# A change to a kernel

A Trainium2 kernel in raw Bass. Each change is traced through the code before it is run; then its result is given, and at the end why.

## The inputs

From the reference program:

~~~python
kernel_name = 'mk_conv_attn_hybrid_d2_conv_nchw256_r4_55dfe7'
~~~

The reference program's inputs, by name, type and shape:

~~~text
x: float32 [32, 64, 56, 56]
L0_conv_weight: float32 [64, 64, 3, 3]
L1_attn_W_q: float32 [64, 32]
L1_attn_W_k: float32 [64, 32]
L1_attn_W_v: float32 [64, 32]
L1_attn_W_o: float32 [32, 64]
L1_attn_b_o: float32 [64]
L1_ffn_Wr: float32 [64, 8]
L1_ffn_br: float32 [8]
L1_ffn_W1: float32 [8, 64, 64]
L1_ffn_b1: float32 [8, 64]
L1_ffn_g1: float32 [8, 64]
L1_ffn_be1: float32 [8, 64]
L1_ffn_m1: float32 [8, 64]
L1_ffn_v1: float32 [8, 64]
L1_ffn_W2: float32 [8, 64, 64]
L1_ffn_b2: float32 [8, 64]
L1_ffn_g2: float32 [8, 64]
L1_ffn_be2: float32 [8, 64]
L1_ffn_m2: float32 [8, 64]
L1_ffn_v2: float32 [8, 64]
L1_ffn_Wo: float32 [8, 64, 64]
L1_ffn_bo: float32 [8, 64]
~~~

## The kernel

This version passes the check below. Parts that the changes do not touch are left out, as marked.

~~~python
import numpy as np
import concourse.bass as bass
from concourse import mybir
from contextlib import ExitStack
F32, F32R = mybir.dt.float32, mybir.dt.float32r
ALU, ACT, AX = mybir.AluOpType, mybir.ActivationFunctionType, mybir.AxisListType
P = 128
C = 64
HW = 56
PAIRS = HW // 2
HALF = PAIRS * HW
S = 2 * HALF
U = 32
HID, EXP = 64, 8
EP = EXP // 2
CH = 4
CW = HALF // CH
CP = PAIRS // CH
QC = 8
QW = HALF // QC
KB = -(-S // P)
# ... lines 22 to 24 left out
KS = 3 * U
MR = 4
# ... lines 27 to 29 left out
RB = -(-HALF // P)
# ... lines 31 to 43 left out
CONV_AT, NORMS_AT, STATS_AT = 3, 10, 85
def timeline(lag):
    order = []
    for c in range(QC):
        for k in range(0, KB, 2):
            order.append((c * STEPS + k, "attend", "score", (c, k)))
            if k + 1 < KB:
                order.append((c * STEPS + k + 1, "attend", "score", (c, k + 1)))
            order.append((c * STEPS + k + VALUE_AFTER, "attend", "value", (c, k)))
        end, stage = ((c + 1) * STEPS, "attend") if c + 1 < QC else (0, "norms")
        order.append((end + 1.5, stage, "gather", (c,)))
        order.append((end + PROJECT_AT + lag, stage, "project", (c,)))
        order += [(end + PROJECT_AT + 1 + DIVIDE_STEP * n + lag, stage, "divide", (c, n)) for n in range(4)]
# ... lines 57 to 64 stand in the diff
    order += [(at + 1, "normalize", "moments", ()), (at + 5 + lag, "normalize", "pair", ()), (at + 8 + lag, "normalize", "shift", ())]
    order += [(at + 12 + 4 * r + lag, "normalize", "pad", (r,)) for r in range(CH)]
    at = CONV_AT
    for kind, q in (("conv", 0), ("mean", 0), ("conv", 1), ("var", 0), ("mean", 1), ("conv", 2), ("var", 1), ("mean", 2),
                    ("conv", 3), ("var", 2), ("mean", 3), ("var", 3)):
        order.append((at + lag, "prepare", kind, (q,)))
        if kind == "var":
            order += [(at + 7 + PROJ_STEP * n, "prepare", "proj", (q, n)) for n in range(4)]
        at += PIECE_STEP
    order += [(at + 5 + 3 * n + lag, "prepare", "values", (n,)) for n in range(2)]
# ... lines 75 to 85 left out
    return sorted(order, key=lambda entry: entry[0])
def rows_needed(c):
    return -(-(c + 1) * 2 * QW // (P * MR))
class Place:
    def __init__(self, slot, use, after):
        self.slot, self.use, self.after = slot, use, after
    def m(self, n):
        return n if self.slot is None else self.slot.count(N_M, N_M0 + n)
    def bank(self):
# ... lines 95 to 98 left out
    def count(self, per, n):
        return self.c * per + n if self.t is None else self.t * (2 * per) + (self.c * per + n)
    def number(self):
        return self.c if self.t is None else self.t * 2 + self.c
def wait(engine, semaphore, value):
    if not isinstance(value, int) or value > 0:
        engine.wait_ge(semaphore, value)
def wait_apart(engine, semaphore, value, passed):
    wait(engine, semaphore, value)
    engine.sem_inc(passed, 1)
ACT_LAG = 0.8
def walk(engine, images, lag, step):
    order = timeline(lag)
    def slot(normalize, prepare, attend, norms):
        stages = {"normalize": normalize, "prepare": prepare, "attend": attend, "norms": norms}
        uses, after = {}, {}
        for _, stage, kind, args in order:
# ... lines 116 to 123 left out
        at = attend if attend is not None else norms
        for _, stage, kind, args in order:
# ... lines 126 to 131 left out
    loops = (images - 4) // 2
    with engine.Fori(0, loops) as t:
        for j in range(2):
            slot(Image(j + 3, t), Image(j + 2, t), Image(j + 1, t), Image(j, t))
    slot(Image(images - 1), Image(images - 2), Image(images - 3), Image(images - 4))
# ... lines 137 to 143 stand in the diff
    with ctx:
        def sb(name, shape, dt=F32):
            return ctx.enter_context(nc.sbuf_tensor(name, shape, dt))
        def sem(name):
            return ctx.enter_context(nc.semaphore(name))
# ... lines 149 to 166 left out
        base = sb("base", [P, 2, HALF])
# ... lines 168 to 171 left out
        neg_max = sb("neg_max", [P, KS + NMR * MR], F32R)
        probs = sb("probs", [P, 4, 2 * QW])
        osb = sb("osb", [P, 2, 2 * QW])
        rden, onorm = sb("rden", [P, QW]), sb("onorm", [P, QW])
# ... lines 176 to 182 stand in the diff
        signs_ready, conv_turned, fills_done = sem("signs_ready"), sem("conv_turned"), sem("fills_done")
        x_loaded, xpk_loaded = sem("x_loaded"), sem("xpk_loaded")
        dve_chain, pool_chain, dve_passed, pool_passed = sem("dve_chain"), sem("pool_chain"), sem("dve_passed"), sem("pool_passed")
        moments_ready, pair_done, gvar_ready, gln_ready, gs_ready, gb_ready = (
            sem(n) for n in ("moments_ready", "pair_done", "gvar_ready", "gln_ready", "gs_ready", "gb_ready"))
        pad_hi, pad_lo = sem("pad_hi"), sem("pad_lo")
        conv_done, tres_ready, mean_done, cent_ready, sq_ready, var_done, rln_ready, rstd_ready, xn_ready, base_ready = (
            sem(n) for n in ("conv_done", "tres_ready", "mean_done", "cent_ready", "sq_ready", "var_done", "rln_ready", "rstd_ready", "xn_ready", "base_ready"))
        m_done, part_hi, m_used = sem("m_done"), sem("part_hi"), sem("m_used")
# ... lines 192 to 200 stand in the diff
            return tile[part, (n - 2) * HALF + q * CW:(n - 2) * HALF + (q + 1) * CW]
        def piece(tile, q):
            return tile[:, q * CW:(q + 1) * CW]
        with nc.Block() as block1:
            @block1.sync
            def _(sp):
                def load(dst, src):
                    sp.dma_start(dst, src).then_inc(loaded_w, 16)
                sp.dma_start(conv_raw[:], conv_w.rearrange("o i a b -> o i (a b)")).then_inc(conv_loaded, 16)
# ... lines 210 to 212 left out
                for h in range(2):
                    rows = slice(h * C, (h + 1) * C)
# ... lines 215 to 219 left out
                sp.wait_ge(fills_done, 1)
                load(wo_st[0:U, :], w_o)
                load(wo_st[C:C + U, :], w_o)
                def fetch(image):
                    n = image.number()
                    if image.c or image.t is not None:
                        sp.wait_ge(pad_hi, image.count(CH, 0))
                        sp.wait_ge(pad_lo, image.count(CH, 0))
                        sp.wait_ge(tres_ready, image.count(CH, 0))
                    src = x_flat[bass.ds(n, 1)].rearrange("i c n -> (i c) n")
                    for h in range(2):
                        sp.dma_start(xin[h * C:(h + 1) * C, :], src).then_inc(x_loaded, 16)
                    for h in range(2):
                        sp.dma_start(xpk[h * C:(h + 1) * C, :].rearrange("c (r w) -> c r w", w=HW),
                                     x_rows[bass.ds(n, 1), h].rearrange("i c r w -> (i c) r w")).then_inc(xpk_loaded, 16)
                def store(image):
                    n, par = image.number(), image.parity
                    def to(dram):
# ... lines 238 to 247 stand in the diff
                store(Image(0))
                fetch(Image(3))
                store(Image(1))
                loops = (images - 4) // 2
                with sp.Fori(0, loops) as t:
                    for j in range(2):
                        fetch(Image(4 + j, t))
                        store(Image(2 + j, t))
# ... lines 256 to 263 stand in the diff
                gp.memset(den_st[:], 0.0)
                gp.memset(pad[:].bitcast(F32), 0.0)
                gp.memset(conv_st[:].bitcast(F32), 0.0)
                gp.memset(eps5[:], 1e-5)
                gp.memset(neg_max[:].bitcast(F32), 0.0)
                gp.memset(feat[:], 0.0)
                gp.memset(probs[:], 0.0)
                for j in range(2):
# ... lines 272 to 275 left out
                    last = gp.memset(vs[j][:, :, U:U + 1], 1.0)
                last.then_inc(fills_done, 1)
                gp.wait_ge(fills_done, 3)
                def step(stage, kind, im, place, *a):
                    if kind == "pad":
                        r, = a
                        rows = slice(r * HW // CH, (r + 1) * HW // CH)
                        cols = slice(r * S // CH, (r + 1) * S // CH)
                        wait_apart(gp, pad_hi, im.count(CH, r + 1), pool_passed)
                        gp.tensor_scalar(xin[:, cols], xin[:, cols], gs[:, 0:1], gb[:, 0:1], ALU.mult, ALU.add).then_inc(pool_chain, 1)
                        gp.wait_ge(pool_chain, im.count(CH, 1 + r))
                        inner = pad[C:P, 1 + rows.start:1 + rows.stop, 1:1 + HW]
                        gp.tensor_tensor(inner, xin[C:P, cols].rearrange("c (h w) -> c h w", w=HW), inner.bitcast(F32), ALU.subtract).then_inc(pad_lo, 1)
                        gp.wait_ge(pad_lo, im.count(CH, r + 1))
                    elif (stage, kind) == ("prepare", "var"):
                        q, = a
                        gp.wait_ge(rstd_ready, im.count(CH, q + 1))
                        gp.tensor_tensor(piece(xn, q), piece(xn, q), rstd[:, q % 2, :], ALU.mult).then_inc(xn_ready, 1)
                        gp.wait_ge(xn_ready, im.count(CH, q + 1))
                        gp.tensor_tensor(piece(base[:, im.parity, :], q), piece(tres, q), piece(xn, q), ALU.add).then_inc(base_ready, 1)
                    elif (stage, kind) == ("norms", "var"):
                        q, = a
                        gp.wait_ge(rstd2_ready, im.count(CH, q + 1))
# ... lines 299 to 308 stand in the diff
                v = nc.vector
                dve.wait_ge(fills_done, 2)
                v.memset(den_st[U:U + 1, :], 1.0)
                v.memset(den_st[C + U:C + U + 1, :], 1.0)
                for j in range(2):
                    v.memset(ks[j][KS:KS + 1, 0:S].bitcast(F32), 1.0)
                    last = v.memset(vs[j][C:P, KB - 1, :], 0.0)
                last.then_inc(fills_done, 1)
# ... lines 317 to 321 left out
                for h in range(2):
                    last = v.tensor_tensor(conv_sign[:, :, h, :], by_tap, conv_neg[:].rearrange("o i t -> o t i"), ALU.subtract)
                last.then_inc(signs_ready, 1)
                dve.wait_ge(loaded_w, 16 * (3 + 2 * 10 + 2))
                v.tensor_copy(ident_r[:], ident[:]).then_inc(setup, 1)
# ... lines 327 to 331 left out
                def step(stage, kind, im, place, *a):
                    par = im.parity
                    if kind == "max":
                        b, m = a
                        dve.wait_ge(m_done, place.m(place.use + 1))
                        v.tensor_reduce(part_max[:, b, m:m + 1], m_bank[place.bank()][:, 0:MW], AX.X, ALU.max).then_inc(m_used, 1)
# ... lines 338 to 376 left out
                    elif stage == "prepare":
# ... lines 378 to 383 left out
                        elif kind == "mean":
                            q, = a
                            dve.wait_ge(mean_done, im.count(CH, q + 1))
                            v.tensor_tensor(piece(xn, q), piece(tres, q), x0[:, 0:CW], ALU.subtract).then_inc(cent_ready, 1)
                        elif kind == "proj":
                            q, n = a
                            which = (qs, ks)[n // 2][par]
                            part = slice(U, 2 * U) if n < 2 else slice(2 * U, 3 * U)
                            dst, src = proj_cols(which, part, q, n), m_bank[place.bank()][part, 0:CW]
                            if n < 2:
                                src = src.rearrange("p (c i) -> p c i", i=QW)
                            dve.wait_ge(part_hi, im.count(4 * CH, 4 * q + n + 1))
                            v.tensor_tensor(dst, src, dst.bitcast(F32), ALU.subtract).then_inc(m_used, 1)
                    elif kind == "project":
                        c, = a
                        dve.wait_ge(proj_done, im.count(QC, c + 1))
                        if c == 0 and im.c:
                            wait(dve, t2_stored, im.count(16, -16))
                    elif kind == "divide":
                        c, n = a
                        cols = slice(c * QW, (c + 1) * QW)
                        if n < 2:
                            half = slice(n * QW // 2, (n + 1) * QW // 2)
                            v.reciprocal(rden[:, half], x1[:, QW + half.start:QW + half.stop]).then_inc(t2_ready, 1)
                            return
                        dve.wait_ge(t2_ready, im.count(4 * QC, 4 * c + n))
                        if n == 2:
                            v.tensor_tensor(onorm[:], x1[:, 0:QW], rden[:], ALU.mult).then_inc(t2_ready, 1)
                        else:
                            v.scalar_tensor_tensor(t2[:, par, cols], onorm[:], bo_col[:, 0:1], base[:, par, cols], ALU.add, ALU.add).then_inc(t2_ready, 1)
# ... lines 414 to 420 stand in the diff
            @block1.scalar
            def _(act):
                s = nc.scalar
                act.preload_act_table_set("natural_log_exp_and_others")
                act.wait_ge(fills_done, 3)
                def step(stage, kind, im, place, *a):
                    par = im.parity
                    if stage == "normalize":
                        if kind == "pair":
                            act.wait_ge(gvar_ready, im.count(1, 1))
                            s.activation(gln[:, 0:1], gvar[:, 0:1], ACT.Ln, bias=eps5[:]).then_inc(gln_ready, 1)
                            act.wait_ge(gln_ready, im.count(1, 1))
                            s.activation(gs[:, 0:1], gln[:, 0:1], ACT.Exp, scale=-0.5).then_inc(gs_ready, 1)
                        elif kind == "pad":
                            r, = a
                            if r == 0:
                                act.wait_ge(gb_ready, im.count(1, 1))
                                wait(act, conv_done, im.count(CH, 0))
                            rows = slice(1 + r * HW // CH, 1 + (r + 1) * HW // CH)
                            cols = slice(r * S // CH, (r + 1) * S // CH)
                            s.activation(pad[:, rows, 1:1 + HW], xin[:, cols].rearrange("c (h w) -> c h w", w=HW), ACT.Identity,
                                         bias=gb[:, 0:1], scale=gs[:, 0:1]).then_inc(pad_hi, 1)
                    elif stage == "prepare":
                        if kind == "mean":
                            q, = a
                            act.wait_ge(cent_ready, im.count(CH, q + 1))
                            s.activation(sq[:, q % 2, :], piece(xn, q), ACT.Square).then_inc(sq_ready, 1)
                        elif kind == "var":
# ... lines 449 to 452 left out
                            s.activation(rstd[:, q % 2, :], rstd[:, q % 2, :], ACT.Exp, scale=-0.5).then_inc(rstd_ready, 1)
                        elif kind == "proj":
                            q, n = a
                            src = m_bank[place.bank()][0:KS, 0:CW]
                            if n < 2:
                                src = src.rearrange("p (c i) -> p c i", i=QW)
                            act.wait_ge(m_done, place.m(place.use + 1))
                            s.activation(proj_cols((qs, ks)[n // 2][par], slice(0, KS), q, n), src, ACT.Copy).then_inc(part_hi, 1)
                        elif kind == "values":
                            n, = a
                            act.wait_ge(v_done, im.count(2, n + 1))
                            b0, b1 = (0, 13) if n == 0 else (13, KB - 1)
                            last = s.activation(vs[par][:, b0:b1, 0:U], x0[:, 0:(b1 - b0) * U].rearrange("p (b u) -> p b u", u=U), ACT.Copy)
                            if n == 1:
                                last = s.activation(vs[par][0:S - b1 * P, b1, 0:U], x0[0:S - b1 * P, (b1 - b0) * U:(b1 - b0 + 1) * U], ACT.Copy)
                            last.then_inc(v_ready, 1)
                    elif kind == "score":
# ... lines 470 to 472 left out
                        s.activation(probs[:, n % 4, :], s_bank[n % 3][:, 0:2 * QW], ACT.Exp, scale=SCALE).then_inc(p_ready, 1)
                    elif kind == "gather":
                        c, = a
                        act.wait_ge(o_done, im.count(QC, c + 1))
                        s.activation(osb[:, c % 2, :], o_bank[:, 0:2 * QW], ACT.Copy).then_inc(o_saved, 1)
                    elif stage == "norms" and kind != "divide":
                        q, = a
                        if kind == "mean":
# ... lines 481 to 495 stand in the diff
                mm = nc.tensor.matmul
                pe.wait_ge(loaded_w, 16 * (3 + 2 * 10 + 2))
                pe.wait_ge(signs_ready, 1)
                for tap in range(9):
                    if tap >= 2:
                        pe.wait_ge(weights_ready, tap - 1)
                    mm(m_bank[tap % 2][:, 0:C], conv_sign[:, tap, :, :].rearrange("o h i -> o (h i)"), ident[0:C, 0:C], start=True, stop=True).then_inc(conv_turned, 1)
                pe.wait_ge(weights_ready, 9)
                pe.wait_ge(setup, 1)
                def step(stage, kind, im, place, *a):
                    par = im.parity
                    if kind == "max":
# ... lines 508 to 510 left out
                        wait(pe, m_used, place.m(place.use - 1))
                        mm(m_bank[place.bank()][:, 0:MW], qs[par][0:KS, b * P:(b + 1) * P], ks[par][0:KS, m * MW:(m + 1) * MW], start=True, stop=True).then_inc(m_done, 1)
                    elif kind == "row":
                        r, = a
                        pe.wait_ge(negmax_ready, im.count(2 * NMR, 2 * r + 2))
                        wait(pe, m_used, place.m(place.use - 1))
                        for b in range(r * MR, min((r + 1) * MR, KB)):
                            last = mm(m_bank[place.bank()][0:KS + 1, b % MR * P:(b % MR + 1) * P], neg_max[:, b:b + KS + 1], ident_r[:], start=True, stop=True)
                        last.then_inc(m_done, 1)
                    elif kind == "score":
                        c, k = a
                        if k == 0:
                            wait(pe, m_used, place.m(place.after))
# ... lines 524 to 527 left out
                    elif kind == "value":
# ... lines 529 to 532 left out
                        for h in range(2):
                            half = slice(h * C, (h + 1) * C)
                            if k + 1 < KB:
                                mm(o_bank[half, 0:2 * QW], vs[par][:, k + h, :], probs[:, (c * KB + k + h) % 4, :], start=k == 0, stop=False)
                            else:
                                last = mm(o_bank[half, h * QW:(h + 1) * QW], vs[par][:, k, :], probs[:, (c * KB + k) % 4, h * QW:(h + 1) * QW], start=False, stop=True)
                        if k + 1 == KB:
                            last.then_inc(o_done, 1)
                    elif kind == "project":
# ... lines 542 to 547 left out
                        for n, weights in enumerate((wo_st, den_st)):
                            for h in range(2):
                                last = mm(x1[h * C:(h + 1) * C, n * QW:(n + 1) * QW], weights[:], osb[:, c % 2, h * QW:(h + 1) * QW], start=True, stop=True)
# ... lines 551 to 572 left out
                    elif kind == "conv":
# ... lines 574 to 579 left out
                        for r in range(4):
                            for dx in range(3):
                                top = 2 * CP * q + r
                                last = mm(x0[:, 0:CW].rearrange("p (r w) -> p r w", w=HW), conv_st[:, r, dx, :],
# ... lines 584 to 591 left out
                    elif kind == "var":
# ... lines 593 to 598 left out
                        mm(x0[:, 0:CW], block[:], sq[:, q % 2, :], start=True, stop=True).then_inc(var_done, 1)
                    elif kind == "proj":
# ... lines 601 to 603 left out
                        wait(pe, m_used, place.m(place.use - 1))
                        h, weights = n % 2, (wq_st, wk_st)[n // 2]
                        rows = slice(h * C, (h + 1) * C)
                        mm(m_bank[place.bank()][:, 0:CW], weights[rows].rearrange("p r u -> p (r u)"), xn[rows, q * CW:(q + 1) * CW], start=True, stop=True).then_inc(m_done, 1)
                    elif kind == "values":
# ... lines 609 to 614 left out
                        b0, b1 = (0, 13) if n == 0 else (13, KB)
                        for b in range(b0, b1):
                            at, end = b * P, min((b + 1) * P, S)
                            while at < end:
                                h, row = at // HALF, at % P
                                stop = min(end, (h + 1) * HALF, at + (P if row == 0 else 64 if row == 64 else 32))
                                last = mm(x0[row:row + stop - at, (b - b0) * U:(b - b0 + 1) * U], xn[h * C:(h + 1) * C, at - h * HALF:stop - h * HALF],
                                          wv_st[h * C:(h + 1) * C, :], start=True, stop=True)
                                at = stop
                        last.then_inc(v_done, 1)
                walk(pe, images, 0.0, step)
# ... lines 626 to 632 stand in the diff
    with ctx:
        def sb(name, shape, dt=F32):
            return ctx.enter_context(nc.sbuf_tensor(name, shape, dt))
        def sem(name):
# ... lines 637 to 649 stand in the diff
        NB = 2 * RB
        logits, shifted, powers, gates = (sb(n, [P, NB, EXP]) for n in ("logits", "shifted", "powers", "gates"))
        top, total, inverse = sb("top", [P, NB]), sb("total", [P, NB]), sb("inverse", [P, NB])
# ... lines 653 to 665 stand in the diff
        half_done = sem("half_done")
# ... lines 667 to 672 stand in the diff
        with nc.Block() as block2:
            @block2.sync
            def _(sp):
                def load(dst, src):
# ... lines 677 to 699 stand in the diff
                s = nc.scalar
                act.preload_act_table_set("natural_log_exp_and_others")
                act.wait_ge(loaded, LOADS)
                act.wait_ge(filled, 2)
                s.activation(tmp["l1"][:], cols["v1"][:], ACT.Ln, bias=eps3[:])
                s.activation(tmp["l2"][:], cols["v2"][:], ACT.Ln, bias=eps3[:])
                s.activation(r2row[:], v2row[:], ACT.Ln, bias=eps3[:]).then_inc(row_ready, 1)
                act.wait_ge(row_ready, 1)
                s.activation(tmp["r1"][:], tmp["l1"][:], ACT.Exp, scale=-0.5)
                s.activation(tmp["r2"][:], tmp["l2"][:], ACT.Exp, scale=-0.5)
                s.activation(s2row[:], r2row[:], ACT.Exp, scale=-0.5).then_inc(row_ready, 1)
# ... lines 711 to 713 left out
            def _(dve):
                v = nc.vector
                links = [0]
                def link(ins):
                    links[0] += 1
                    ins.then_inc(chain, 1)
# ... lines 720 to 727 stand in the diff
                    link(v.tensor_tensor(tmp["d" + n][:], cols["b" + n][:], cols["m" + n][:], ALU.subtract))
                    link(v.tensor_tensor(tmp["p" + n][:], tmp["d" + n][:], tmp["s" + n][:], ALU.mult))
# ... lines 730 to 736 stand in the diff
                last.then_inc(c2_ready, 1)
                dve.wait_ge(b3_done, 1)
                v.tensor_tensor(b3w[:, 0, :], bank4[0:EXP, 0, 0:C], b3f[:], ALU.add)
                v.tensor_tensor(b3w[:, 1, :], bank4[0:EXP, 0, 0:C], b3f[:], ALU.add)
                dve.wait_ge(logits_done, 1)
                link(v.scalar_tensor_tensor(logits[:], bank4[:, 1, 0:NB * EXP].rearrange("p (b e) -> p b e", e=EXP), 1.0 / images,
                                            br_row[:].rearrange("p (b e) -> p b e", b=1).broadcast_to([P, NB, EXP]), ALU.mult, ALU.add))
                link(v.tensor_reduce(top[:], logits[:], AX.X, ALU.max))
                v.tensor_tensor(shifted[:], logits[:], top[:].rearrange("p (b e) -> p b e", e=1).broadcast_to([P, NB, EXP]), ALU.subtract).then_inc(shift_ready, 1)
# ... lines 746 to 748 left out
                v.tensor_tensor(gates[:], powers[:], inverse[:].rearrange("p (b e) -> p b e", e=1).broadcast_to([P, NB, EXP]), ALU.mult).then_inc(gates_ready, 1)
                for n in range(TURN_BANKS):
                    b1_, b0_ = min(4 * n + 4, NB), 4 * n
                    dve.wait_ge(turned, n + 1)
                    v.tensor_copy(gates_t[:, b0_ * P:b1_ * P], bank3[0:EXP, n % 2, 0:(b1_ - b0_) * P]).then_inc(turn_saved, 1)
            @block2.tensor
            def _(pe):
                mm = nc.tensor.matmul
                pe.wait_ge(c2_ready, 1)
                for e in range(EP):
                    last = mm(bank4[0:EXP, 0, 0:C], c2_st[:, e, :], w3f[:, e, :], start=e == 0, stop=e == EP - 1)
                last.then_inc(b3_done, 1)
                for b in range(NB):
                    if b == RB:
                        last.then_inc(half_done, 1)
                        pe.wait_ge(half_done, 1)
                    rows = slice(b // RB * C, (b // RB + 1) * C)
                    at = b % RB * P
                    last = mm(bank4[:, 1, b * EXP:(b + 1) * EXP], feat[rows, at:at + P], wr_sb[rows, :], start=True, stop=True)
                last.then_inc(logits_done, 1)
                pe.wait_ge(gates_ready, 1)
                for n in range(TURN_BANKS):
                    if n >= 2:
                        pe.wait_ge(turn_saved, n - 1)
                    for b in range(4 * n, min(4 * n + 4, NB)):
                        last = mm(bank3[0:EXP, n % 2, b % 4 * P:(b % 4 + 1) * P], gates[:, b, :], ident[:], start=True, stop=True)
                    last.then_inc(turned, 1)
        class Turn:
            def __init__(self, half, r, g=0):
                self.half, self.r, self.g = half, r, g
            def count(self, per, n):
                return self.half * (CH * groups * per) + self.r * (groups * per) + self.g * per + n
            def block_count(self, per, n):
                return self.half * (CH * per) + self.r * per + n
        def turns(engine, prologue, body, drain=None):
            with engine.Fori(0, 2) as half:
                with engine.Fori(0, CH) as r:
# ... lines 786 to 788 left out
                    with engine.Fori(1, groups) as g:
                        body(Turn(half, r, g), True)
                    if drain is not None:
                        drain(Turn(half, r, groups))
        def part(dram, turn, j):
            return dram[bass.ds(turn.g * 4 + j, 1), bass.ds(turn.half, 1), :, bass.ds(turn.r * CW, CW)].rearrange("i a c n -> (i a c) n")
        with nc.Block() as block3:
            @block3.sync
            def _(sp):
                def body(turn, _):
# ... lines 799 to 806 stand in the diff
                            sp.dma_start(res[h * C:(h + 1) * C, p, :], part(t2_dram, turn, 2 * p + h)).then_inc(res_loaded[p], 16)
                turns(sp, None, body)
            @block3.gpsimd
            def _(gp):
                def body(turn, _):
                    for p in range(2):
                        gp.wait_ge(res_loaded[p], turn.count(32, 32))
                        if p == 0:
                            gp.wait_ge(gate_saved, turn.block_count(EP + 1, EP + 1))
# ... lines 816 to 825 left out
            def _(act):
                s = nc.scalar
                def prologue(turn):
                    act.wait_ge(fin_ready[1], turn.block_count(groups, 0))
                    act.wait_ge(res_ready[1], turn.block_count(groups, 0))
                    for e in range(EP + 1):
                        act.wait_ge(gate_done, turn.block_count(EP + 1, e + 1))
                        s.activation(gate_w[:, e, :] if e < EP else bias_w[:], bank4[:, e % 2, 0:CW], ACT.Copy).then_inc(gate_saved, 1)
                def body(turn, _):
# ... lines 835 to 841 stand in the diff
                v = nc.vector
                def body(turn, carried):
                    for n in range(2 * EP):
                        e = n % EP
# ... lines 846 to 852 stand in the diff
                        if n == EP:
                            finish(turn, 0)
                def finish(turn, p):
                    now, p = turn.count(1, p + 1 if p == 0 else 0), p % 2
# ... lines 857 to 859 left out
                    v.tensor_tensor(fin[:, p, :], bank3[:, p, 0:CW], res[:, p, :], ALU.add).then_inc(fin_ready[p], 1)
# ... lines 861 to 864 left out
            def _(pe):
                mm = nc.tensor.matmul
                def prologue(turn):
                    for e in range(EP + 1):
                        wait_apart(pe, gate_saved, turn.block_count(EP + 1, max(e - 1, 0)), gate_passed)
                        weights = select[:, e, :] if e < EP else b3w[:].rearrange("e a c -> e (a c)")
                        mm(bank4[:, e % 2, 0:CW], weights, gates_t[:, bass.ds(turn.half * RW + turn.r * CW, CW)], start=True, stop=True).then_inc(gate_done, 1)
                def layer1(turn, n):
# ... lines 873 to 891 stand in the diff
                    if e == 0:
                        pe.wait_ge(fin_ready[p], turn.count(1, 0))
                    pe.wait_ge(h2_ready, turn.count(2 * EP, n + 1))
                    for j in range(2):
                        last = mm(bank3[j * C:(j + 1) * C, p, 0:CW], w3f[:, e, :], h2[:, n % 2, j, :], start=e == 0, stop=e == EP - 1)
                    if e == EP - 1:
# ... lines 898 to 903 stand in the diff
                        if n >= 2 or carried:
                            layer3(turn, n - 2)
                def drain(turn):
                    layer2(turn, -1)
                    layer3(turn, -2)
                    layer3(turn, -1)
                turns(pe, prologue, body, drain)
# ... lines 911 to 922 stand in the diff
def constants():
    n = np.arange(P)
    ident = np.eye(P, dtype=np.float32)
    block = (n[:, None] // C == n[None, :] // C).astype(np.float32) / C
    pair = (n[:, None] // 2 == n[None, :] // 2).astype(np.float32) / 2
    expert = 2 * np.arange(EP)[:, None] + n[None, :] // HID
    select = (np.arange(EXP)[:, None, None] == expert[None]).astype(np.float32)
    return {"ident": ident, "block": block, "pair": pair, "select": select}
def kernel(**inputs):
# ... lines 932 to 935 left out
    for name, a in [(n, inputs[n]) for n in INPUTS] + list(constants().items()):
        a = np.ascontiguousarray(a)
        arrays[f"in_{name}_dram"] = a
        args.append(nc.dram_tensor(f"in_{name}_dram", a.shape, F32, kind="ExternalInput").ap())
# ... lines 940 to 944 left out
~~~

## The check

Each version is built for the chip and then run in the instruction-level simulator with its race detector on. The run must end, and the outputs must be finite and agree with the reference within bounds. A version can fail by a data race, a semaphore race, a deadlock, NaN or inf, wrong values, a read of memory that it has not written, or a refusal by the build. The simulator fills memory that was never written with NaN and refuses most reads of bytes that still belong to an earlier tile.

## Change 1, to the kernel above

~~~diff
--- before.py
+++ after.py
@@ -57,8 +57,6 @@
     at = NORMS_AT
     for kind, q in (("mean", 0), ("mean", 1), ("var", 0), ("mean", 2), ("var", 1), ("mean", 3), ("var", 2), ("var", 3)):
         order.append((at + lag, "norms", kind, (q,)))
-        if kind == "var":
-            order.append((at + 5 + lag, "norms", "hi", (q,)))
         at += NORM_STEP
     order += [(STATS_AT + 2.5 * m, "normalize", "stats", (m,)) for m in range(MC)]
     at = STATS_AT + 2.5 * MC
@@ -137,7 +135,7 @@
     slot(None, Image(images - 1), Image(images - 2), Image(images - 3))
     slot(None, None, Image(images - 1), Image(images - 2))
     slot(None, None, None, Image(images - 1))
-def attention_phase(nc, images, x, conv_w, w_q, w_k, w_v, w_o, b_o, ident_in, block_in, pair_in, t2_dram, hi_dram, lo_dram, ident, feat):
+def attention_phase(nc, images, x, conv_w, w_q, w_k, w_v, w_o, b_o, ident_in, block_in, pair_in, t2_dram, x2_dram, ident, feat):
     x_rows = x.rearrange("i c (r a) w -> i a c r w", a=2)
     x_flat = x.rearrange("i c h w -> i c (h w)")
     ctx = ExitStack()
@@ -176,7 +174,6 @@
         t2 = sb("t2", [P, 2, HALF])
         xn2 = sb("xn2", [P, HALF])
         sq2, rstd2 = sb("sq2", [P, 2, CW]), sb("rstd2", [P, 2, CW])
-        hi, lo = sb("hi", [P, HALF], F32R), sb("lo", [P, HALF], F32R)
         pb = [ctx.enter_context(nc.psum_tensor(f"bank{j}", [P, 512], F32)) for j in range(8)]
         s_bank, o_bank, m_bank, x0, x1 = pb[0:3], pb[3], pb[4:6], pb[6], pb[7]
         conv_loaded, loaded_w, weights_ready, setup = sem("conv_loaded"), sem("loaded_w"), sem("weights_ready"), sem("setup")
@@ -192,9 +189,9 @@
         v_done, v_ready = sem("v_done"), sem("v_ready")
         negmax_ready, row_done, row_ready = sem("negmax_ready"), sem("row_done"), sem("row_ready")
         s_done, p_ready, o_done, o_saved, proj_done, t2_ready = (sem(n) for n in ("s_done", "p_ready", "o_done", "o_saved", "proj_done", "t2_ready"))
-        mean2_done, cent2_ready, sq2_ready, var2_done, rln2_ready, rstd2_ready, xn2_ready, feat_ready, hi_ready, lo_ready = (
-            sem(n) for n in ("mean2_done", "cent2_ready", "sq2_ready", "var2_done", "rln2_ready", "rstd2_ready", "xn2_ready", "feat_ready", "hi_ready", "lo_ready"))
-        t2_stored, hi_stored, lo_stored = sem("t2_stored"), sem("hi_stored"), sem("lo_stored")
+        mean2_done, cent2_ready, sq2_ready, var2_done, rln2_ready, rstd2_ready, xn2_ready, feat_ready = (
+            sem(n) for n in ("mean2_done", "cent2_ready", "sq2_ready", "var2_done", "rln2_ready", "rstd2_ready", "xn2_ready", "feat_ready"))
+        t2_stored, x2_stored = sem("t2_stored"), sem("x2_stored")
         def proj_cols(tile, part, q, n):
             if n < 2:
                 return tile[part, 0:S].rearrange("p (c a i) -> p c a i", a=2, i=QW)[:, q * CW // QW:(q + 1) * CW // QW, n, :]
@@ -238,10 +235,8 @@
                         return dram[bass.ds(n, 1)].rearrange("i a c n -> (i a c) n")
                     sp.wait_ge(t2_ready, image.count(4 * QC, 4 * QC))
                     sp.dma_start(to(t2_dram), t2[:, par, :]).then_inc(t2_stored, 16)
-                    sp.wait_ge(hi_ready, image.count(CH, CH))
-                    sp.dma_start(to(hi_dram), hi[:].bitcast(F32)).then_inc(hi_stored, 16)
-                    sp.wait_ge(lo_ready, image.count(CH, CH))
-                    sp.dma_start(to(lo_dram), lo[:].bitcast(F32)).then_inc(lo_stored, 16)
+                    sp.wait_ge(xn2_ready, image.count(CH, CH))
+                    sp.dma_start(to(x2_dram), xn2[:]).then_inc(x2_stored, 16)
                 fetch(Image(0))
                 fetch(Image(1))
                 fetch(Image(2))
@@ -256,8 +251,7 @@
                 store(Image(images - 2))
                 store(Image(images - 1))
                 sp.wait_ge(t2_stored, 16 * images)
-                sp.wait_ge(hi_stored, 16 * images)
-                sp.wait_ge(lo_stored, 16 * images)
+                sp.wait_ge(x2_stored, 16 * images)
             @block1.gpsimd
             def _(gp):
                 gp.memset(wo_st[:], 0.0).then_inc(fills_done, 1)
@@ -299,10 +293,6 @@
                         gp.tensor_tensor(piece(xn2, q), piece(xn2, q), rstd2[:, q % 2, :], ALU.mult).then_inc(xn2_ready, 1)
                         gp.wait_ge(xn2_ready, im.count(CH, q + 1))
                         gp.tensor_tensor(piece(feat, q), piece(feat, q), piece(xn2, q), ALU.add).then_inc(feat_ready, 1)
-                        gp.wait_ge(hi_ready, im.count(CH, q + 1))
-                        if q == 0:
-                            wait(gp, lo_stored, im.count(16, 0))
-                        gp.tensor_tensor(piece(lo, q), piece(xn2, q), piece(hi, q).bitcast(F32), ALU.subtract).then_inc(lo_ready, 1)
                 walk(gp, images, ACT_LAG, step)
             @block1.vector
             def _(dve):
@@ -414,7 +404,8 @@
                     elif stage == "norms" and kind == "mean":
                         q, = a
                         if q == 0:
-                            wait(dve, lo_ready, im.count(CH, 0))
+                            wait(dve, feat_ready, im.count(CH, 0))
+                            wait(dve, x2_stored, im.count(16, 0))
                         dve.wait_ge(mean2_done, im.count(CH, q + 1))
                         v.tensor_tensor(piece(xn2, q), piece(t2[:, par, :], q), x1[:, 0:CW], ALU.subtract).then_inc(cent2_ready, 1)
                 walk(dve, images, DVE_LAG, step)
@@ -481,15 +472,12 @@
                             act.wait_ge(cent2_ready, im.count(CH, q + 1))
                             s.activation(sq2[:, q % 2, :], piece(xn2, q), ACT.Square).then_inc(sq2_ready, 1)
                         elif kind == "var":
+                            if q >= 2:
+                                act.wait_ge(xn2_ready, im.count(CH, q - 1))
                             act.wait_ge(var2_done, im.count(CH, q + 1))
                             s.activation(rstd2[:, q % 2, :], x1[:, 0:CW], ACT.Ln, bias=eps5[:]).then_inc(rln2_ready, 1)
                             act.wait_ge(rln2_ready, im.count(CH, q + 1))
                             s.activation(rstd2[:, q % 2, :], rstd2[:, q % 2, :], ACT.Exp, scale=-0.5).then_inc(rstd2_ready, 1)
-                        elif kind == "hi":
-                            act.wait_ge(xn2_ready, im.count(CH, q + 1))
-                            if q == 0:
-                                wait(act, hi_stored, im.count(16, 0))
-                            s.activation(piece(hi, q), piece(xn2, q), ACT.Copy).then_inc(hi_ready, 1)
                 walk(act, images, ACT_LAG, step)
             @block1.tensor
             def _(pe):
@@ -626,7 +614,7 @@
 def rows_of(w):
     return w.rearrange("(e a) h k -> a h e k", a=2)
 def expert_phase(nc, images, w_r, b_r, w1, b1, g1, be1, m1, v1, w2, b2, g2, be2, m2, v2, w3, b3, select_in,
-                 t2_dram, hi_dram, lo_dram, out, ident, feat):
+                 t2_dram, x2_dram, out, ident, feat):
     out_rows = out.rearrange("i c (r a) w -> i a c r w", a=2)
     groups = images // 4
     ctx = ExitStack()
@@ -637,13 +625,13 @@
             return ctx.enter_context(nc.semaphore(name))
         eps3 = sb("eps3", [P, 1])
         select = sb("select", [EXP, EP, P])
-        w1f = sb("w1f", [P, EXP * HID])
-        w1h, w1l = sb("w1h", [P, EXP * HID], F32R), sb("w1l", [P, EXP * HID], F32R)
-        w2f = sb("w2f", [P, EP, P])
+        w1f = sb("w1f", [P, EXP, HID])
+        w2f = sb("w2f", [P, EXP, HID])
         w3f = sb("w3f", [P, EP, C])
         g2row, v2row, r2row, s2row = (sb(n, [P, EXP * HID]) for n in ("g2row", "v2row", "r2row", "s2row"))
-        cols = {n: sb("col_" + n, [P, EP]) for n in ("b1", "g1", "be1", "m1", "v1", "b2", "g2", "be2", "m2", "v2")}
-        tmp = {n: sb("tmp_" + n, [P, EP]) for n in ("l1", "r1", "s1", "d1", "p1", "c1", "l2", "r2", "s2", "d2", "p2", "c2", "n2")}
+        cols = {n: sb("col_" + n, [P, 2 * EP if n[-1] == "1" else EP]) for n in ("b1", "g1", "be1", "m1", "v1", "b2", "g2", "be2", "m2", "v2")}
+        tmp = {n: sb("tmp_" + n, [P, 2 * EP if n[-1] == "1" else EP])
+               for n in ("l1", "r1", "s1", "d1", "p1", "c1", "l2", "r2", "s2", "d2", "p2", "c2", "n2")}
         c2_st = sb("c2_st", [P, EP, EXP])
         b3f, b3w = sb("b3f", [EXP, C]), sb("b3w", [EXP, 2, C])
         wr_sb, br_row = sb("wr_sb", [P, EXP]), sb("br_row", [P, EXP])
@@ -653,13 +641,13 @@
         gates_t = sb("gates_t", [EXP, 2 * RW])
         gate_w = sb("gate_w", [P, EP, CW])
         bias_w = sb("bias_w", [P, CW])
-        xs = sb("xs", [P, 4, CW], F32R)
+        xs = sb("xs", [P, 4, CW])
         res = sb("res", [P, 2, CW])
         h1, h2 = sb("h1", [P, 2, 2, CW]), sb("h2", [P, 2, 2, CW])
         fin = sb("fin", [P, 2, CW])
         pb = [ctx.enter_context(nc.psum_tensor(f"ebank{j}", [P, 2, 512], F32)) for j in range(4)]
         bank1, bank2, bank3, bank4 = pb
-        b_bank = (bank2, bank4)
+        a_bank = (bank1, bank4)
         loaded, filled, cols_ready, row_ready, chain, w_ready = (sem(n) for n in ("loaded2", "filled2", "cols_ready", "rows_ready2", "chain2", "w_ready2"))
         c2_ready, b3_done, logits_done, shift_ready, powers_ready, gates_ready, turned, turn_saved = (
             sem(n) for n in ("c2_ready", "b3_done", "logits_done", "shift_ready", "powers_ready", "gates_ready", "turned", "turn_saved"))
@@ -667,6 +655,7 @@
         gate_done, gate_saved, gate_passed = sem("gate_done"), sem("gate_saved"), sem("gate_passed")
         xs_loaded, res_loaded = ([sem(f"{n}{p}") for p in range(2)] for n in ("xs_loaded", "res_loaded"))
         a_done, c_done, res_ready, fin_ready, stored = ([sem(f"{n}{p}") for p in range(2)] for n in ("a_done", "c_done", "res_ready", "fin_ready", "stored"))
+        tile_passed = sem("tile_passed")
         a_half, h1_ready, b_done, h2_ready = (
             sem(n) for n in ("a_half", "h1_ready", "b_done", "h2_ready"))
         TURN_BANKS = -(-NB // 4)
@@ -677,23 +666,22 @@
                     sp.dma_start(dst, src).then_inc(loaded, 16)
                 load(select[:], select_in)
                 for h in range(2):
-                    load(w1f[h * C:(h + 1) * C, :].rearrange("d (e h) -> d e h", h=HID), w1.rearrange("e d h -> d e h"))
+                    load(w1f[h * C:(h + 1) * C, :, :], w1.rearrange("e d h -> d e h"))
+                    load(w2f[h * C:(h + 1) * C, :, :], w2.rearrange("e h k -> h e k"))
                     load(wr_sb[h * C:(h + 1) * C, :], w_r)
                     load(w3f[h * C:(h + 1) * C, :, :], rows_of(w3)[h])
                     for name, src in (("b1", b1), ("g1", g1), ("be1", be1), ("m1", m1), ("v1", v1), ("b2", b2), ("g2", g2), ("be2", be2), ("m2", m2), ("v2", v2)):
-                        sp.dma_start(cols[name][h * C:(h + 1) * C, :], src.rearrange("(e a) h -> a h e", a=2)[h], allow_slow_non_contiguous=True).then_inc(loaded, 16)
+                        sp.dma_start(cols[name][h * C:(h + 1) * C, 0:EP], src.rearrange("(e a) h -> a h e", a=2)[h], allow_slow_non_contiguous=True).then_inc(loaded, 16)
+                    for name, src in (("b1", b1), ("g1", g1), ("be1", be1), ("m1", m1), ("v1", v1)):
+                        sp.dma_start(cols[name][h * C:(h + 1) * C, EP:2 * EP], src.rearrange("(e a) h -> a h e", a=2)[1 - h], allow_slow_non_contiguous=True).then_inc(loaded, 16)
                 load(b3f[:], b3)
                 load(br_row[:], b_r.partition_broadcast(P))
                 load(g2row[:], g2.rearrange("e k -> (e k)").partition_broadcast(P))
                 load(v2row[:], v2.rearrange("e k -> (e k)").partition_broadcast(P))
-                sp.wait_ge(filled, 1)
-                for h in range(2):
-                    load(w2f[h * C:(h + 1) * C, :, h * HID:(h + 1) * HID], rows_of(w2)[h])
-            LOADS = 16 * (1 + 2 * 13 + 4 + 2)
+            LOADS = 16 * (1 + 2 * 19 + 4)
             @block2.gpsimd
             def _(gp):
-                gp.memset(w2f[:], 0.0).then_inc(filled, 1)
-                gp.memset(c2_st[:], 0.0)
+                gp.memset(c2_st[:], 0.0).then_inc(filled, 1)
                 gp.memset(eps3[:], 1e-3).then_inc(filled, 1)
             @block2.scalar
             def _(act):
@@ -720,8 +708,6 @@
                     dve.wait_ge(chain, links[0])
                 dve.wait_ge(loaded, LOADS)
                 dve.wait_ge(filled, 2)
-                link(v.tensor_copy(w1h[:], w1f[:]))
-                v.tensor_tensor(w1l[:], w1f[:], w1h[:].bitcast(F32), ALU.subtract)
                 dve.wait_ge(row_ready, 2)
                 for n in "12":
                     v.tensor_tensor(tmp["s" + n][:], cols["g" + n][:], tmp["r" + n][:], ALU.mult)
@@ -730,7 +716,7 @@
                     link(v.tensor_tensor(tmp["c" + n][:], tmp["p" + n][:], cols["be" + n][:], ALU.add))
                 v.tensor_scalar(tmp["n2"][:], tmp["c2"][:], -1.0, None, ALU.mult)
                 link(v.tensor_tensor(s2row[:], s2row[:], g2row[:], ALU.mult))
-                v.tensor_tensor(w2f[:], w2f[:], s2row[:].rearrange("p (e m) -> p e m", e=EP), ALU.mult)
+                v.tensor_tensor(w2f[:], w2f[:], s2row[:].rearrange("p (e m) -> p e m", e=EXP), ALU.mult)
                 for e in range(EXP):
                     rows = slice((e % 2) * HID, (e % 2 + 1) * HID)
                     last = v.tensor_copy(c2_st[rows, e // 2, e:e + 1], tmp["c2"][rows, e // 2:e // 2 + 1])
@@ -799,8 +785,8 @@
                     for p in range(2):
                         sp.wait_ge(a_done[p], turn.count(1, 0))
                         for j in (2 * p, 2 * p + 1):
-                            sp.dma_start(xs[0:C, j, :].bitcast(F32), part(hi_dram, turn, j)).then_inc(xs_loaded[p], 16)
-                            sp.dma_start(xs[C:P, j, :].bitcast(F32), part(lo_dram, turn, j)).then_inc(xs_loaded[p], 16)
+                            sp.dma_start(xs[0:C, j, :], part(x2_dram, turn, j)).then_inc(xs_loaded[p], 16)
+                            sp.dma_start(xs[C:P, j, :], part(x2_dram, turn, j ^ 1)).then_inc(xs_loaded[p], 16)
                     for p in range(2):
                         sp.wait_ge(fin_ready[p], turn.count(1, 0))
                         for h in range(2):
@@ -835,7 +821,10 @@
                     for n in range(2 * EP):
                         act.wait_ge(a_half, turn.count(2 * EP, n + 1))
                         e = n % EP
-                        s.activation(h1[:, n % 2, :, :], bank1[:, :, 0:CW], ACT.Relu, bias=tmp["c1"][:, e:e + 1], scale=tmp["s1"][:, e:e + 1]).then_inc(h1_ready, 1)
+                        for j in range(2):
+                            at = j * EP + e
+                            last = s.activation(h1[:, n % 2, j, :], a_bank[n % 2][:, j, 0:CW], ACT.Relu, bias=tmp["c1"][:, at:at + 1], scale=tmp["s1"][:, at:at + 1])
+                        last.then_inc(h1_ready, 1)
                 turns(act, prologue, body)
             @block3.vector
             def _(dve):
@@ -846,7 +835,7 @@
                         if n == 0:
                             dve.wait_ge(gate_saved, turn.block_count(EP + 1, EP))
                         dve.wait_ge(b_done, turn.count(2 * EP, n + 1))
-                        v.scalar_tensor_tensor(h2[:, n % 2, :, :], b_bank[n % 2][:, :, 0:CW], tmp["n2"][:, e:e + 1],
+                        v.scalar_tensor_tensor(h2[:, n % 2, :, :], bank2[:, :, 0:CW], tmp["n2"][:, e:e + 1],
                                                gate_w[:, e:e + 1, :].broadcast_to([P, 2, CW]), ALU.max, ALU.mult).then_inc(h2_ready, 1)
                         if n == 0 and carried:
                             finish(turn, -1)
@@ -873,19 +862,25 @@
                     p, e = n // EP, n % EP
                     if e == 0:
                         pe.wait_ge(xs_loaded[p], turn.count(64, 64))
-                    pe.wait_ge(h1_ready, turn.count(2 * EP, n))
-                    for j in range(2):
-                        mm(bank1[:, j, 0:CW], w1h[:, e * P:(e + 1) * P], xs[:, 2 * p + j, :], start=True, stop=False)
-                        last = mm(bank1[:, j, 0:CW], w1l[:, e * P:(e + 1) * P], xs[:, 2 * p + j, :], start=False, stop=True)
+                    wait_apart(pe, h1_ready, turn.count(2 * EP, max(n - 1, 0)), tile_passed)
+                    bank = a_bank[n % 2]
+                    for half, rows in enumerate((slice(0, C), slice(C, P))):
+                        for out, of, side in ((rows, e * 2, 0), (slice(C - half * C, P - half * C), e * 2 + 1, 1)):
+                            last = mm(bank[out, half, 0:CW], w1f[rows, of, :], xs[rows, 2 * p + side, :], start=True, stop=True)
                     last.then_inc(a_half, 1)
                 def layer2(turn, n):
-                    pe.wait_ge(h1_ready, turn.count(2 * EP, n + 1))
                     if n >= 0:
-                        pe.wait_ge(h2_ready, turn.count(2 * EP, max(n - 1, 0)))
-                    for j in range(2):
-                        last = mm(b_bank[n % 2][:, j, 0:CW], w2f[:, n % EP, :], h1[:, n % 2, j, :], start=True, stop=True)
-                        if j == 0 and n % EP == EP - 1:
-                            last.then_inc(a_done[n // EP % 2], 1)
+                        pe.wait_ge(h2_ready, turn.count(2 * EP, n))
+                    else:
+                        pe.wait_ge(h2_ready, turn.count(2 * EP, -1))
+                    wait_apart(pe, h1_ready, turn.count(2 * EP, n + 1), tile_passed)
+                    for half, rows in enumerate((slice(0, C), slice(C, P))):
+                        for side in range(2):
+                            which = side ^ half
+                            out = slice(which * C, (which + 1) * C)
+                            last = mm(bank2[out, half, 0:CW], w2f[rows, n % EP * 2 + which, :], h1[rows, n % 2, side, :], start=True, stop=True)
+                            if half + side == 0 and n % EP == EP - 1:
+                                last.then_inc(a_done[n // EP % 2], 1)
                     last.then_inc(b_done, 1)
                 def layer3(turn, n):
                     p, e = n // EP % 2, n % EP
@@ -898,6 +893,8 @@
                         last.then_inc(c_done[p], 1)
                 def body(turn, carried):
                     for n in range(2 * EP):
+                        if n == 1 and not carried:
+                            pe.wait_ge(gate_saved, turn.block_count(EP + 1, EP + 1))
                         layer1(turn, n)
                         if n >= 1 or carried:
                             layer2(turn, n - 1)
@@ -911,12 +908,11 @@
 def build(nc, images, x, conv_w, w_q, w_k, w_v, w_o, b_o, w_r, b_r, w1, b1, g1, be1, m1, v1,
           w2, b2, g2, be2, m2, v2, w3, b3, ident_in, block_in, pair_in, select_in, out):
     t2_dram = nc.dram_tensor("t2_dram", (images, 2, C, HALF), F32).ap()
-    hi_dram = nc.dram_tensor("hi_dram", (images, 2, C, HALF), F32).ap()
-    lo_dram = nc.dram_tensor("lo_dram", (images, 2, C, HALF), F32).ap()
+    x2_dram = nc.dram_tensor("x2_dram", (images, 2, C, HALF), F32).ap()
     with nc.sbuf_tensor("ident", [P, P], F32) as ident, nc.sbuf_tensor("feat", [P, RW], F32) as feat:
-        attention_phase(nc, images, x, conv_w, w_q, w_k, w_v, w_o, b_o, ident_in, block_in, pair_in, t2_dram, hi_dram, lo_dram, ident, feat)
+        attention_phase(nc, images, x, conv_w, w_q, w_k, w_v, w_o, b_o, ident_in, block_in, pair_in, t2_dram, x2_dram, ident, feat)
         expert_phase(nc, images, w_r, b_r, w1, b1, g1, be1, m1, v1, w2, b2, g2, be2, m2, v2, w3, b3, select_in,
-                     t2_dram, hi_dram, lo_dram, out, ident, feat)
+                     t2_dram, x2_dram, out, ident, feat)
 INPUTS = ["x", "L0_conv_weight", "L1_attn_W_q", "L1_attn_W_k", "L1_attn_W_v", "L1_attn_W_o", "L1_attn_b_o", "L1_ffn_Wr", "L1_ffn_br",
           "L1_ffn_W1", "L1_ffn_b1", "L1_ffn_g1", "L1_ffn_be1", "L1_ffn_m1", "L1_ffn_v1",
           "L1_ffn_W2", "L1_ffn_b2", "L1_ffn_g2", "L1_ffn_be2", "L1_ffn_m2", "L1_ffn_v2", "L1_ffn_Wo", "L1_ffn_bo"]
~~~

### Trace

1. Hunks in order.
- timeline: "norms"/"hi" entries go.
- attention signature: one `x2_dram`. Tiles `hi`, `lo` and their semaphores go; `x2_stored` is new.
- `store` sends `xn2` after `xn2_ready`; the final waits are renamed.
- gpsimd: the `lo` subtract goes. Vector: norms mean waits on `feat_ready` and `x2_stored`. Scalar: norms var gains a wait on `xn2_ready`; "hi" goes.
- Expert tiles: `w1f`, `w2f` become [P, EXP, HID]; the "1" columns get 8 entries; `xs` is F32; `a_bank = (bank1, bank4)`; `tile_passed` is new.
- Block 2: loads, `LOADS`, memsets, the w1 split and the w2 scaling.
- Block 3: xs loads, the scalar Relu, vector reading `bank2`, layer1, layer2, and a gate wait at n == 1. build follows.

2. Removed "hi" on scalar. It held `xn2_ready >= q+1`, which also ordered gpsimd's read of `rstd2[:, q % 2]` before its reuse. The new line is `if q >= 2: act.wait_ge(xn2_ready, im.count(CH, q - 1))`. At q=2 it wants 1, the multiply of q=0; at q=3 it wants 2, the multiply of q=1. For q=0 of the next image the slot was last read by multiply 2. Scalar waits `var2_done`, which needs the square, which needs `cent2_ready`, and vector gave that only after `feat_ready >= CH*n`, after all four multiplies. Both slots are ordered.

3. `sq2` reuse. Order is mean0, mean1, var0, mean2, var1, mean3, var2, var3. Square 2 follows scalar's wait for `var2_done` 1, and square 3 follows 2. The removal does not touch this.

4. `xn2` overwrite. Its last readers are the feat add and the new DMA. The next image's writer at q=0 waits `feat_ready` im.count(4, 0) and `x2_stored` im.count(16, 0). Image 1 wants 4 and 16, image 2 wants 8 and 32. The gpsimd multiply increments `xn2_ready` four times per image, and `store` waits for all four, so the DMA reads finished data. The feat add only reads alongside it.

5. Can the vector wait on `x2_stored` cycle? For norms of image n it needs store(n-1). SP reaches that after fetch(n+1), which wants pads and tres of image n, made two or more slots earlier. store(n-1) also wants `t2_ready` and `xn2_ready` of n-1, products of the previous slot. For the last image, store(images-2) stands before store(images-1). No instruction behind the vector wait is needed. Block 1 ends only after `sp.wait_ge(x2_stored, 16 * images)`.

6. Load total. select is 1. Per h: w1f, w2f, wr, w3f make 4, plus 10 columns, plus 5 swapped columns, 19. Then b3f, br_row, g2row, v2row are 4. 1+38+4 = 43, matching `16 * (1 + 2 * 19 + 4)`. `filled` gets one increment from c2_st and one from eps3, so waits for 2 cover both. SP's removed wait guarded only the w2f memset, which is gone.

7. Column shapes. Keys ending "1" are [P, 8] in both `cols` and `tmp`; "2" stays [P, 4]. Each product mixes one kind only. Columns 4..7 are written by `[1 - h]`: rows 0-63 hold expert 2e+1, rows 64-127 expert 2e. `w2f` is scaled by `s2row` seen as e=8, m=64, matching (e k).

8. layer1 values, p=0. xs upper rows hold image j, lower rows image j^1. Half 0, rows 0:64: side 0 is image 0 with expert 2e into out 0:64; side 1 is image 1 with 2e+1 into 64:128. Half 1, rows 64:128: side 0 is image 1 with 2e into 64:128; side 1 is image 0 with 2e+1 into 0:64. Relu j=0 needs (2e, 2e+1), column e; j=1 needs (2e+1, 2e), column 4+e. `at = j * EP + e` gives exactly these.

9. layer2 values. Half 0: side 0 gives which=0, expert 2e of image 0, into bank2[0:64, 0]; side 1 gives which=1, expert 2e+1 of image 0, into [64:128, 0]. Half 1: side 0 gives which=1, 2e+1 of image 1, into [64:128, 1]; side 1 gives 2e of image 1 into [0:64, 1]. So j is the image and the rows are stacked experts, as gate_w, n2 and w3f expect. For n=-1 the index is 3*2+which, experts 6 and 7.

10. Do row tiles meet in a bank? The Trainium skill's PSUM page says different row tiles of one tiling mode writing one bank × quadrant at once collide. Each [P, 2, 512] tile spans two banks, and index `half` selects one: bank .0 gets rows 0:64, .1 gets 64:128, in both layers. The prologue is different: K=8 at row tile 0 writes bank4.1, then layer1(1) writes it from row tile 64. Before it stands `pe.wait_ge(gate_saved, turn.block_count(EP + 1, EP + 1))`, so those gates were finished and read.

11. Back into the next prologue: bank4 was written by layer1(7) and read by Relu 7. The drain's layer2(-1) waits `h1_ready` at turn.count(8, 0) with g=groups, the full total, before gate e=0. Closed on the same PE queue.

12. layer1 bank reuse. n=2 rewrites bank1 after wanting `h1_ready` 1, Relu 0; n=7 wants 6, Relu 5. n=0 wants every earlier Relu, which is more than needed. Relu's increment is on the second activation of the FIFO engine.

13. bank2 is now single. layer2(n) waits `h2_ready` n, the vector read of n-1: n=0 wants 0 within the turn, n=6 wants 6, and n=-1 wants 8g-1, which covers item -2. h1[n % 2] is rewritten after `a_half` n+1; layer2(n-2) was issued before layer1(n), and the TensorE page says matmuls complete in program order. h2[n % 2] is rewritten after `b_done` n+1, after layer3(n-2).

14. Does the single bank close a cycle with `finish`? Vector after h2(0) waits in finish(-1) for layer3(-1), which PE issues in iteration 1 right after layer2(0). layer2(1) comes in iteration 2 and needs only h2(0). After h2(4), finish(0) needs layer3(3), in iteration 5 after layer2(4). layer3(4), in iteration 6, wants fin_ready[1] of the previous turn, given at n=0. No cycle. The n == 1 gate wait needs scalar's prologue, which depends on the previous block's vector finish, already fed by the drain. Part of the vector drain is left out and unchanged.

15. `a_done` fires on the first matmul of layer2(3) or layer2(-1), after `h1_ready` proved that layer1 read the last xs of that p. `xs_loaded` remains four DMAs, 64. `tile_passed` is only incremented, never waited on. All operands are fp32 in SBUF, outputs start at 0 or 64, and 392 columns fit a bank. `out` is local to each function, and `out_rows` is formed earlier. Tiles shrink in both phases.

16. Weighing: no fault found. The riskiest new access is layer1(1) writing bank4 right after the gate broadcasts, closed by the n == 1 wait on `gate_saved`; next is the DMA out of `xn2`, closed by `x2_stored`. The forecast is that the version passes, with residual risk in unseen lines.

Verdict before the run: it passes the check (chance of passing: 85 in 100).

### Result

The version passed the check. It also gave the right result on a Trainium2 chip.

## Why change 1 passed

A near version failed with a data race:

~~~text
PsumBankConflict: PSUM bank conflict (core 0): PE WRITE(ebank3) and the earlier Activation READ(ebank3) both use PSUM bank 7, partitions 64-95, and nothing orders them: the earlier instruction is Activation instruction #8235 and engine PE is only synchronized with Activation instructions through #8234.
Prior Instruction I-18495 : ACT Activation wait:S[gate_done]>=R[Activation_tmp_18492] out=[dt.float32@gate_w_set+1176:[[1568, 128], [1, 392]]] in=[dt.float32@ebank3_set+512:[[1024, 128], [1, 392]], 0, 1, 0] func=ActivationFunctionType.Copy  update:S[gate_saved]++1
[cut]
~~~

From that version to this one:

~~~diff
--- before.py
+++ after.py
@@ -894,4 +894,6 @@
                 def body(turn, carried):
                     for n in range(2 * EP):
+                        if n == 1 and not carried:
+                            pe.wait_ge(gate_saved, turn.block_count(EP + 1, EP + 1))
                         layer1(turn, n)
                         if n >= 1 or carried:
~~~

The case could most easily break at bank4, which now serves both the gate broadcasts and the odd layer1 items through `a_bank = (bank1, bank4)`. In the first group of a block, layer1(1) waits only for `h1_ready` at `turn.count(2 * EP, max(n - 1, 0))`, which is count 0 of that turn. No Relu of this turn is demanded, so nothing shows that scalar has finished its copies out of bank4.

The prologue itself waits for at most `max(e - 1, 0)` = 3 saved gates, at e=4, so PE knows only of copies 0 to 2. The line that closes this is `pe.wait_ge(gate_saved, turn.block_count(EP + 1, EP + 1))`, which wants all 5.

The near version lacks it. Its message names the copy into gate_w+1176, which is 3*392 and so e=3, reading ebank3+512, the second half of bank4. PE is synchronized through the instruction before it, the e=2 copy. The write to partitions 64-95 of bank 7 is likely the half 1, side 0 matmul of layer1(1).

The deciding rule is that two engines on one PSUM bank × quadrant must be ordered, reads included. It stands in the message and in the Trainium skill's PSUM page. The near version on a chip: not run.

The trace in hindsight. The forecast was right. Step 10 decided it: it names layer1(1) writing bank4 after the prologue and closes it with the `gate_saved` wait for all 5 copies. It argues first from two row tiles meeting in bank4's second half, and then adds that the gates were "finished and read"; the message shows that second reason, the scalar read. Step 16 again ranks this access as the riskiest. The recounts hold: 43 loads, `h1_ready` 6 at n=7, `h2_ready` 8g-1 for n=-1. Step 14 rests partly on left-out lines of the vector drain; the clean run settles that no deadlock arises there, and also the doubts about the `x2_stored` cycle in step 5 and the single bank2.

To carry over. When a PSUM bank that a prologue's broadcasts use is also given to a double-buffered matmul output, check that the first write in the body waits for the last prologue read, since the prologue's own reuse waits stop short of it.
